# A change to a kernel

A Trainium2 kernel in raw Bass. Each change is traced through the code before it is run; then its result is given, and at the end why.

## The inputs

From the reference program:

~~~python
kernel_name = 'mk_cond_seq_d4_seqx_r4_95fc21'
~~~

The reference program's inputs, by name, type and shape:

~~~text
x: float32 [8, 512, 256]
itok_B_34_63: int32 [8]
fside_Bx16xSxS_0: float32 [8, 16, 512, 512]
itok_B_0_15: int32 [8]
condB_theta: float32 [8]
condB_phi: float32 [8]
mask_Bx1xSxS_bk0: bool [8, 1, 512, 512]
L0_cond_W_ada: float32 [256, 512]
L0_cond_b_ada: float32 [512]
L0_cond_Wq: float32 [256, 256]
L0_cond_bq: float32 [256]
L0_cond_Wk: float32 [256, 256]
L0_cond_bk: float32 [256]
L0_cond_Wv: float32 [256, 256]
L0_cond_bv: float32 [256]
L0_cond_Wo: float32 [256, 256]
L0_cond_bo: float32 [256]
L0_cond_W1: float32 [256, 1024]
L0_cond_b1: float32 [1024]
L0_cond_W2: float32 [1024, 256]
L0_cond_b2: float32 [256]
L0_cond_g2: float32 [256]
L0_cond_beta2: float32 [256]
L1_cond_down_W: float32 [64, 256]
L1_cond_down_b: float32 [64]
L1_cond_up_W: float32 [256, 64]
L1_cond_up_b: float32 [256]
L1_cond_expert_W: float32 [16, 64, 64]
L1_cond_expert_b: float32 [16, 64]
L1_cond_domain_emb: float32 [16, 64]
L1_cond_ln_gamma: float32 [256]
L1_cond_ln_beta: float32 [256]
L3_cond_down_W: float32 [64, 256]
L3_cond_down_b: float32 [64]
L3_cond_up_W: float32 [256, 64]
L3_cond_up_b: float32 [256]
L3_cond_expert_W: float32 [16, 64, 64]
L3_cond_expert_b: float32 [16, 64]
L3_cond_domain_emb: float32 [16, 64]
L3_cond_ln_gamma: float32 [256]
L3_cond_ln_beta: float32 [256]
~~~

## The kernel

This version passes the check below. Parts that the changes do not touch are left out, as marked.

~~~python
from contextlib import ExitStack
import numpy as np
import concourse.bass as bass
from concourse import mybir
F32 = mybir.dt.float32
BF16 = mybir.dt.bfloat16
F32R = mybir.dt.float32r
I32 = mybir.dt.int32
U8 = mybir.dt.uint8
ALU = mybir.AluOpType
ACT = mybir.ActivationFunctionType
P = 128
B, S, D, H, HD, F = 8, 512, 256, 16, 16, 1024
A, E = 64, 16
QT = S // P
DC = D // P
# ... lines 17 to 62 left out
        self.sem, self.per, self.ahead = sem, per, ahead
# ... lines 64 to 77 left out
def setup_programs(nc, ctx, d, v, k, bank, w_ada):
    def sb(name, shape, dt=F32):
        return ctx.enter_context(nc.sbuf_tensor(name, shape, dt))
    def sem(name):
        return ctx.enter_context(nc.semaphore(name))
# ... lines 83 to 108 left out
    def angles(dve):
# ... lines 110 to 116 left out
        link(dve.tensor_scalar(tokf[:, 1], tokf[:, 0], 0.01, None, ALU.mult))
        link(dve.tensor_copy(tokf[:, 2], tokf[:, 0]))
        for part in (64.0, 32.0, 4.0):
            link(dve.scalar_tensor_tensor(tokf[:, 3], tokf[:, 1], -part, tokf[:, 2], ALU.mult, ALU.add))
            link(dve.tensor_copy(tokf[:, 2], tokf[:, 3]))
        link(dve.scalar_tensor_tensor(tokf[:, 3], tokf[:, 2], 0.01, tokf[:, 1], ALU.mult, ALU.add))
        link(dve.tensor_scalar(tokf[:, 1], tokf[:, 3], 4000.0, None, ALU.mult))
        link(dve.tensor_scalar(arg[:, 0], tokf[:, 1], freq[:, 0:1], None, ALU.mult))
        link(dve.tensor_scalar(arg[:, 1], tokf[:, 1], freq[:, 0:1], None, ALU.mult))
        link(dve.scalar_tensor_tensor(turns[:], arg, 1.0 / (2.0 * np.pi), quarter[:], ALU.mult, ALU.add))
        link(dve.tensor_scalar(turns[:], turns[:], 12582912.0, None, ALU.add))
        link(dve.tensor_scalar(turns[:], turns[:], -12582912.0, None, ALU.add))
        for part in TWO_PI_PARTS:
            link(dve.scalar_tensor_tensor(arg, turns[:], -part, arg, ALU.mult, ALU.add))
        link(dve.scalar_tensor_tensor(arg, quarter[:], 2.0 * np.pi, arg, ALU.mult, ALU.add))
        dve.tensor_scalar(arg, arg, 3.1415925, -3.1415925, ALU.min, ALU.max).then_inc(sines, 1)
    def domains(dve):
# ... lines 134 to 137 left out
        link(dve.tensor_scalar(k["domf"][:, 3], k["domf"][:, 2], -1.0, 1.0, ALU.mult, ALU.add))
    def rotations(dve):
        dve.wait_ge(sines, 2)
        for i in range(2):
            link(dve.tensor_scalar(rotp[:, i], k["trig"][:, 5 - i], pairs[:, 1:2], None, ALU.mult))
            link(dve.scalar_tensor_tensor(k["rot"][:, i], k["trig"][:, 3 - i], pairs[:, 0:1], rotp[:, i],
                                          ALU.mult, ALU.add))
    def modulation(dve):
        dve.wait_ge(ada_done, 1)
        for c in range(4):
            link(dve.tensor_scalar(k["ada"][:, c], ada_ps[:, c], b_ada[:, c:c + 1], 1.0 if c < DC else 0.0,
                                   ALU.add, ALU.add))
# ... lines 150 to 206 left out
def attention_block(nc, d, v, k, x1_dram, pieces_dram):
    with ExitStack() as ctx:
# ... lines 209 to 212 left out
        def sem(name):
            return ctx.enter_context(nc.semaphore(name))
# ... lines 215 to 297 left out
        first_loads = [(xin[:], v["x"][:, 0], x_in.sem)] + [(dst, src, early_in) for dst, src in early]
        first_loads += [(mraw[:], v["mask"][:, 0], mask_in.sem)] + [(dst, src, weights_in) for dst, src in later]
# ... lines 300 to 308 left out
        def read_of(use, b):
# ... lines 310 to 312 left out
            count = dict(XT=xt_done, Q=proj_done, K=proj_done, V=vst_done, O=normed, C=cont_done, W=x1_done)[what]
            if what in "QK":
                i = 2 * i + "QK".index(what)
            return count.sem, count.at(b - back, i + 1)
        @block.sync
        def _(sp):
            setup["load"](sp)
            for m, (dst, src, arrived) in enumerate(first_loads):
                sp.dma_start(dst, src).then_inc(arrived, 16)
# ... lines 322 to 339 left out
            def store_pieces(b, c, first=False):
# ... lines 341 to 343 left out
                for qk in range(2):
                    sp.wait_ge(cut_done.sem, cut_done.at(b, 2 * c + qk + 1))
                    apart(sp, sp_apart)
                    for i, n in enumerate((3, 3, 2)):
                        src = pieces[:, qk, i:i + 1].to_broadcast([P, n, S]) if qk == 0 else pieces[:, qk, 0:n]
                        sp.dma_start(pieces_dram[qk, c, 3 * i:3 * i + n].rearrange("i p t -> p i t"), src
                                     ).then_inc(pieces_out[c][qk].sem, 16)
            def load_stack(b, c, qk, first=False):
# ... lines 352 to 356 left out
                src = pieces_dram[qk, c].rearrange("i (e h) t -> (i e) h t", e=HD)
                sp.dma_start((stack_q, stack_k)[qk][:, c * HC:(c + 1) * HC], src).then_inc(stack_in[c].sem, 16)
# ... lines 359 to 364 left out
            def load_first_stack(qk, heads, arrived):
                sp.wait_ge(pieces_out[0][qk].sem, pieces_out[0][qk].at(-1, 48))
                src = pieces_dram[qk, 0].rearrange("i (e h) t -> (i e) h t", e=HD)
                sp.dma_start((stack_q, stack_k)[qk][:, heads], src[:, heads]).then_inc(arrived, 16)
# ... lines 369 to 429 left out
        def _(pe):
# ... lines 431 to 457 left out
            def turn(b, n):
# ... lines 459 to 543 left out
            def iteration(b, first=False, last=False):
                banks = SpareBanks("last" if last else "middle")
                for n in range(STEPS):
# ... lines 547 to 554 left out
                    turn(b, n)
# ... lines 556 to 601 left out
        def _(dve):
# ... lines 603 to 607 left out
            def add_bias(b, n):
# ... lines 609 to 615 left out
                dve.tensor_tensor_reduce(out=prob[:, n % NT, :], in0=s_bank[n % 3][:, :],
                                         in1=bias[:, h % NB, t, :], scale=-1.0, scalar=3e38,
                                         op0=ALU.add, op1=ALU.min, accum_out=nmax[:, n % NT:n % NT + 1]
                                         ).then_inc(biased.sem, 1)
            def take_turned(b, n):
                h, t = n // QT, n % QT
                dve.wait_ge(turned.sem, turned.at(b, n + 1))
                dve.wait_ge(weighed.sem, weighed.at(b, h // G - (h % G == 0)))
                dve.tensor_copy(pt[:, pt_slot(h), :, t * P:(t + 1) * P],
                                t_bank[n % 2][:, :].rearrange("p (c q) -> p c q", c=QT)).then_inc(evac[1].sem, 1)
# ... lines 626 to 644 left out
            def normalise(b, banks=None):
                dve.wait_ge(std_done.sem, std_done.at(b, 1))
                link(dve.reciprocal(rstd[:], std[:]))
                for t in range(QT):
                    last = dve.tensor_scalar(xin[:, t], xin[:, t] if banks is None else first_tile(banks, t), mv[:, t, 0:1], rstd[:, t:t + 1],
                                             ALU.subtract, ALU.mult)
                last.then_inc(xhat_done.sem, 1)
            def low_parts(b):
                for c in range(DC):
                    dve.wait_ge(xth_done.sem, xth_done.at(b, c + 1))
                    dve.wait_ge(xt_done.sem, xt_done.at(b, c + 1))
                    dve.tensor_tensor(xtl[:, c], xt[:, c], xth[:, c], ALU.subtract).then_inc(xtl_done.sem, 1)
            def spare_use(banks, m, b, first=False):
# ... lines 658 to 664 left out
                elif what == "XT":
# ... lines 666 to 672 left out
                    dve.tensor_scalar(xt[:, i], s[:, :], scale, shift, ALU.mult, ALU.add).then_inc(xt_done.sem, 1)
                elif what == "V":
                    if i == 0 and not first:
                        dve.wait_ge(val_done.sem, val_done.at(b - 1, NG))
                    for t in range(2):
                        last = dve.tensor_tensor(vst[:, 2 * i + t], s[:, t * D:(t + 1) * D], bv[:], ALU.add)
                    last.then_inc(vst_done.sem, 1)
                elif what == "O":
                    o = s[:, :].rearrange("p (t j e) -> p t j e", t=QT, j=G)
                    link(dve.reciprocal(rsum[:], o[:, :, :, HD:HD + 1]))
                    dve.tensor_tensor(con[:, :, i * G * HD:(i + 1) * G * HD].rearrange("p t (j e) -> p t j e", j=G),
                                      o[:, :, :, 0:HD], rsum[:].to_broadcast([P, QT, G, HD]), ALU.mult
                                      ).then_inc(normed.sem, 1)
                elif what == "W":
                    dve.wait_ge(res_done.sem, res_done.at(b - back - 1, 1))
                    dve.wait_ge(x1_out.sem, x1_out.at(b - back, 0))
                    dve.scalar_tensor_tensor(x1[:, i], s[:, :], vec["bo"][:, i:i + 1], xres[:, i],
                                             ALU.add, ALU.add).then_inc(x1_done.sem, 1)
            def iteration(b, first=False, last=False):
                banks = SpareBanks("last" if last else "middle")
                for n in range(STEPS + 1):
# ... lines 694 to 697 left out
                    if n - 1 in DVE_TAKES:
                        take_turned(b, n - 1)
# ... lines 700 to 713 left out
            def cut(u):
# ... lines 715 to 717 left out
                high, mid, low = (pieces[:, u % 2, i, :] for i in range(3))
                if u >= 2:
                    link(dve.tensor_copy(high, proj[:, u % 2]))
                    link(dve.tensor_tensor(rest[:], proj[:, u % 2], high, ALU.subtract))
                    link(dve.tensor_copy(mid, rest[:]))
                    dve.tensor_tensor(low, rest[:], mid, ALU.subtract).then_inc(cut_done.sem, 1)
                    dve.wait_ge(cut_done.sem, cut_done.at(-1, u + 1))
                else:
                    dve.tensor_copy(high, proj[:, u % 2]).then_inc(piece_made, 1)
                    dve.wait_ge(piece_made, 3 * u + 1)
                    link(dve.tensor_tensor(rest[:], proj[:, u % 2], high, ALU.subtract))
                    dve.tensor_copy(mid, rest[:]).then_inc(piece_made, 1)
                    dve.wait_ge(piece_made, 3 * u + 2)
                    dve.tensor_tensor(low, rest[:], mid, ALU.subtract).then_inc(piece_made, 1)
# ... lines 732 to 746 left out
            for m, name in enumerate(("wq", "wk")):
                dve.wait_ge(w_high, m + 1)
                dve.tensor_tensor(wl[name], w[name], wh[name], ALU.subtract).then_inc(w_low, 1)
            dve.tensor_scalar(bq_scaled[:], vec["bq"], HD ** -0.5, None, ALU.mult).then_inc(bq_made, 1)
# ... lines 751 to 757 left out
            dve.tensor_tensor(wl["wv"], w["wv"], wh["wv"], ALU.subtract).then_inc(w_low, 1)
# ... lines 759 to 771 left out
        def _(act):
# ... lines 773 to 777 left out
            def take_turned(b, n):
                h, t = n // QT, n % QT
                act.wait_ge(turned.sem, turned.at(b, n + 1))
                act.wait_ge(weighed.sem, weighed.at(b, h // G - (h % G == 0)))
                act.copy(pt[:, pt_slot(h), :, t * P:(t + 1) * P],
                         t_bank[n % 2][:, :].rearrange("p (c q) -> p c q", c=QT)).then_inc(evac[0].sem, 1)
# ... lines 784 to 786 left out
            def high_parts(b):
                act.wait_ge(vst_done.sem, vst_done.at(b - 1, 2))
                for c in range(DC):
                    act.wait_ge(xt_done.sem, xt_done.at(b, c + 1))
                    act.copy(xth[:, c], xt[:, c]).then_inc(xth_done.sem, 1)
# ... lines 792 to 796 left out
            def take_context(b, g):
                act.wait_ge(weighed.sem, weighed.at(b, g + 1))
                act.wait_ge(normed.sem, normed.at(b, g))
                act.copy(osb[:], o_bank[:, :]).then_inc(o_out.sem, 1)
            def spare_use(banks, m, b, first=False):
# ... lines 802 to 806 left out
                if what == "C":
                    act.copy(cont[:, i], s[:, :]).then_inc(cont_done.sem, 1)
# ... lines 809 to 815 left out
            def iteration(b, first=False, last=False):
                banks = SpareBanks("last" if last else "middle")
                for n in range(STEPS + 1):
# ... lines 819 to 822 left out
                    if n > 0 and n - 1 not in DVE_TAKES:
                        take_turned(b, n - 1)
# ... lines 825 to 846 left out
            for name in ("wq", "wk"):
                act.copy(wh[name], w[name]).then_inc(w_high, 1)
            act.wait_ge(weights_in, 16 * len(later))
            act.copy(wh["wv"], w["wv"]).then_inc(w_high, 1)
# ... lines 851 to 860 left out
        def _(pool):
# ... lines 862 to 867 left out
            def cut(b, u):
# ... lines 869 to 872 left out
                high, mid, low = (pieces[:, qk, i, :] for i in range(3))
                apart(pool, pool_apart)
                link(b, pool.tensor_scalar(high, proj[:, u % 2], 1.0, 0.0, ALU.mult, ALU.add))
                link(b, pool.tensor_tensor(rest[:], proj[:, u % 2], high, ALU.subtract))
                apart(pool, pool_apart)
                link(b, pool.tensor_scalar(mid, rest[:], 1.0, 0.0, ALU.mult, ALU.add))
                pool.tensor_tensor(low, rest[:], mid, ALU.subtract).then_inc(cut_done.sem, 1)
                pool.wait_ge(cut_done.sem, cut_done.at(b, u + 1))
            def copy_values(b, g, first=False):
# ... lines 882 to 886 left out
                for t in range(QT):
                    last = pool.tensor_scalar(val[:, t, G * g:G * (g + 1), 0:HD],
                                              vst[:, t, G * HD * g:G * HD * (g + 1)].rearrange("p (j e) -> p j e", j=G),
                                              1.0, 0.0, ALU.mult, ALU.add)
                last.then_inc(val_done.sem, 1)
            def early_mask_term(b, t, first=False):
# ... lines 893 to 899 left out
                pool.tensor_scalar(
                    mterm_early[:, t, :], mraw[:, t, :], MASKED, 0.0, ALU.mult, ALU.add
                ).then_inc(early_term.sem, 1)
            def late_mask_term(b, t, first=False):
# ... lines 904 to 907 left out
                pool.tensor_scalar(
                    mterm_late[:, t, :], mraw[:, t, :], MASKED, 0.0, ALU.mult, ALU.add
                ).then_inc(late_term.sem, 1)
            def mask_bias(b, h):
# ... lines 912 to 919 left out
                pool.tensor_tensor(bias[:, h % NB, tiles], bias[:, h % NB, tiles], mterm[:, tiles], ALU.add
                                   ).then_inc(masked.sem, 1)
            def split_first_layer(step):
# ... lines 923 to 926 left out
                else:
                    pool.wait_ge(k["w1_made"], 1)
                    pool.tensor_tensor(w1l, w1_raw, w1h, ALU.subtract).then_inc(k["w1_made"], 1)
            def split_second_layer():
# ... lines 931 to 937 left out
                pool.tensor_tensor(w2l[:], w2_raw, w2h[:], ALU.subtract).then_inc(made, 1)
            def split_conditions():
# ... lines 940 to 947 left out
                for l in range(2):
                    for r in range(2):
                        last = pool.tensor_tensor(dwl[:, l, :, r], k["down_w"][:, l], dwh[:, l, :, r], ALU.subtract)
                last.then_inc(made, 1)
                pool.tensor_tensor(uwl[:], k["up_w"], uwh[:], ALU.subtract).then_inc(made, 1)
# ... lines 953 to 955 left out
            def mix_experts(step):
# ... lines 957 to 959 left out
                if step < 2:
# ... lines 961 to 964 left out
                    mix_link(step + 1, pool.tensor_tensor(
                        wid[rows], unit, domf[rows, None, 3, :, None].to_broadcast([A, 2, B, A]), ALU.mult))
                elif step == 2:
                    pool.wait_ge(k["chosen"], 16 * B)
                    mix_link(3, pool.tensor_tensor(wsel, expert_w, domf[:, None, 2, :, None].to_broadcast([P, 2, B, A]),
                                                   ALU.mult))
                else:
                    mix_link(4, pool.tensor_tensor(expert_w, wsel, wid, ALU.add))
                    mix_link(5, pool.tensor_tensor(bsel[:], expert_b, domf[:, None, 2].to_broadcast([P, 2, B]), ALU.mult))
                    pool.tensor_tensor(k["expert_b"][:], bsel[:], domain_emb, ALU.add).then_inc(k["mix_step"], 1)
            def keep_residual(b, first=False):
# ... lines 976 to 979 left out
                pool.tensor_scalar(xres[:], xt[:], 1.0, 0.0, ALU.mult, ALU.add).then_inc(res_done.sem, 1)
# ... lines 981 to 1028 left out
def network_block(nc, d, v, k, x1_dram):
    with ExitStack() as ctx:
        def sb(name, shape, dt=F32):
            return ctx.enter_context(nc.sbuf_tensor(name, shape, dt))
        def sem(name):
            return ctx.enter_context(nc.semaphore(name))
# ... lines 1035 to 1038 left out
        turn = sb("turn", [P, 3, DC, B])
# ... lines 1040 to 1042 left out
        x2 = sb("x2", [P, DC, S])
        x4 = sb("x4", [P, DC, S])
        xh = sb("xh", [P, 3, QT, D])
        feat, hh, hl = k["xt"], k["xth"], k["xtl"]
# ... lines 1047 to 1049 left out
        x24h, x24l = (sb(n, [P, 2, DC, S], F32R) for n in ("x24h", "x24l"))
# ... lines 1051 to 1059 left out
        bank = [ctx.enter_context(nc.psum_tensor(f"bank{i}", [P, 512], F32)) for i in range(8)]
        def count(name, per, made=0):
            return Count(sem(name), per, -made)
        def wait(eng, signal, j, n):
            value = signal.at(j, n)
            if value > 0:
                eng.wait_ge(signal.sem, value)
        x1t_in = Count(k["x1t_in"], 16, -16)
        x1r_in, stored = count("x1r_in", 16), count("stored", 16)
        to_t = [count(f"to_t{i}", 1, made=int(i == 0)) for i in range(3)]
        bn_done = [count(f"bn_done{i}", 1, made=int(i == 0)) for i in range(3)]
        stat_done = [count(f"stat_done{i}", 1, made=int(i == 0)) for i in range(3)]
        std_done = [count("std_done0", 1, made=1)]
        shifted = [None] + [count(f"shifted{i}", 1) for i in (1, 2)]
        rstd_done = [count(f"rstd_done{i}", 1, made=int(i == 0)) for i in range(3)]
        norm_done = [count(f"norm_done{i}", 1, made=int(i == 0)) for i in range(3)]
        to_f = [count(f"to_f{i}", 1, made=int(i == 0)) for i in range(2)]
        feat_done = [count(f"feat_done{i}", DC, made=DC * int(i == 0)) for i in range(2)]
        hh_done, hl_done = count("hh_done", DC, made=DC), count("hl_done", DC, made=DC)
        w1_done = count("w1_done", FC, made=FIRST_F)
# ... lines 1080 to 1086 stand in the diff
        down_done = [count(f"down_done{i}", 1) for i in range(2)]
        gelu_done = [count(f"gelu_done{i}", 2) for i in range(2)]
        hid_done = [count(f"hid_done{i}", 1) for i in range(2)]
        ew_done = [count(f"ew_done{i}", 3) for i in range(2)]
        expert_done = [count(f"expert_done{i}", 1) for i in range(2)]
        exw_done = [count(f"exw_done{i}", 2) for i in range(2)]
        exo_done = [count(f"exo_done{i}", 1) for i in range(2)]
        up_done = [count(f"up_done{i}", 1) for i in range(2)]
        x3_done = [count(f"x3_done{i}", DC) for i in range(2)]
        scaled, out_made = count("scaled", 1), count("out_made", 1)
        eps_set, half_set = sem("eps_set"), sem("half_set")
        minus_half = sb("minus_half3", [P, QT])
        w2_in = k["w2_in"]
        EH, ET = S // 2, QT // 2
        end_x24 = [(x24h[:, 0], x24l[:, 0]), (gh[:, 0:DC], gh[:, DC:2 * DC])]
        end_hid, end_exo, end_wide = (hid[:, 0], gl[:, 0]), (exo[:, 0], gl[:, 1]), (wide[:, 0], g[:, 2])
        end_feat, end_x4 = g[:, 0:DC], k["big"][:, 2, 0:DC]
        end_x3 = k["big"][:, 3].rearrange("p (l c) s -> p l c s", l=2)
        end_xh = (xh[:, 0], k["big"][:, 2, DC:2 * DC].rearrange("p i (u d) -> p (i u) d", d=D))
        end_res = x3[:, 0].rearrange("p c (u d) -> p (c u) d", d=D)
        end_stats, end_mv = sb("end_stats", [P, 2, QT, 6]), sb("end_mv", [P, 2, QT, 2])
        end_std, end_rstd = sb("end_std", [P, 2, QT]), sb("end_rstd", [P, 2, QT])
        end_high, end_low, end_down, end_gelu, end_hidden, end_expert, end_wided, end_exod, end_up, end_sum, end_tok, \
            end_shifted, end_root, end_norm = (sem("end_" + n) for n in (
                "high", "low", "down", "gelu", "hidden", "expert", "wided", "exod", "up", "sum", "tok", "shifted", "root",
# ... lines 1112 to 1117 stand in the diff
        def nth(l, h):
            return 2 * l + h + 1
        dve_apart = sem("dve_apart3")
        pool_apart = sem("pool_apart3")
# ... lines 1122 to 1130 stand in the diff
            return not isinstance(j, int) or 0 <= j - lag < B
        def features(tokens, i):
            return tokens.rearrange("p (f c) -> p c f", c=DC) if i == 2 else tokens.rearrange("p (c f) -> p c f", c=DC)
        def halves(tokens):
            return tokens.rearrange("p (c f) -> p c f", c=DC)
        @block.sync
        def _(sp):
            def load(j, buf, arrived, used):
                wait(sp, used, j - 1, used.per)
                if j == B - 1:
                    sp.wait_ge(k["x1_last"], 16)
                apart(sp, sp_apart)
# ... lines 1143 to 1149 left out
            def iteration(j):
                if on(j, -2) and j >= 0:
                    load(j + 2, x1t, x1t_in, to_t[0])
                if on(j, 0):
                    load(j, x1r[:], x1r_in, x2_done)
                if on(j, 3) and j - 3 < B - 2:
# ... lines 1156 to 1167 left out
                if h == 0:
                    store(B - 2)
            wait(sp, stored, B - 2, 16)
            sp.wait_ge(end_stored, 32)
        @block.tensor
        def _(pe):
            ident = k["ident"]
            T_BANK = (6, 2, 4)
            def to_tokens(j, i, src, ready):
                wait(pe, ready, j, ready.per)
                if i == 0:
                    wait(pe, x3_done[1], j - 4, DC)
# ... lines 1180 to 1186 stand in the diff
                    for c in range(DC):
                        at = (t % 2) * D + c * P
                        last = pe.transpose(bank[T_BANK[i] + t // 2][:, at:at + P], src[:, c, t * P:(t + 1) * P],
                                            ident[:])
                last.then_inc(to_t[i].sem, 1)
            def to_features(j, i):
                wait(pe, norm_done[i], j, 1)
                if i == 0:
                    wait(pe, x4_done, j - 3, DC)
                for c in range(DC):
                    at = slice(c * P, (c + 1) * P) if i == 0 else slice(c, D, DC)
# ... lines 1198 to 1231 left out
            def down(j, l, at=None):
                wait(pe, low_done[l], j, DC)
                wait(pe, high_done[l], j, DC)
                wait(pe, norm_done[0], j + (l + 2), 1)
                parts = [(w, c, x) for c in range(DC) for w, x in ((dwh, x24h), (dwh, x24l), (dwl, x24h))]
# ... lines 1237 to 1239 left out
                                     start=(n == 0), stop=(n == len(parts) - 1))
                last.then_inc(down_done[l].sem, 1)
            def expert(j, l, at=None):
                wait(pe, hid_done[l], j, 1)
                wait(pe, ew_done[l], j, 3)
                for n, w in enumerate((ewh, ewl)):
                    last = pe.matmul(bank[6 + l if at is None else at][:, :], w[:, l].rearrange("p r a -> p (r a)"),
                                     hid[:, l, :],
                                     start=(n == 0), stop=(n == 1))
                last.then_inc(expert_done[l].sem, 1)
            def up(j, l, at=None):
# ... lines 1251 to 1257 stand in the diff
                    for n, w in enumerate((uwh, uwl)):
                        last = pe.matmul(bank[at + c][:, :], w[:, l, c * P:(c + 1) * P], exo[:, l, :],
                                         start=(n == 0), stop=(n == 1))
                last.then_inc(up_done[l].sem, 1)
            def iteration(j):
                if on(j, 2):
                    to_tokens(j - 2, 1, x3[:, 0], x3_done[0])
                for n in range(2 * FC):
                    if on(j, 0) and n >= FC:
                        second_layer(j, n - FC)
                    elif j > 0 and on(j, 0) or j == 0 and n >= FIRST_F:
                        first_layer(j, n)
                    if n == 0 and on(j, 3):
                        to_tokens(j - 3, 2, x3[:, 1], x3_done[1])
                    if n == TOKENS_AT and on(j, -1):
                        to_tokens(j + 1, 0, x1t, x1t_in)
                    if n == TO_ROTATE_AT and on(j, 2):
                        to_features(j - 2, 1)
                    if n == INPUT_AT and on(j, -1):
                        to_features(j + 1, 0)
                    for l in range(2):
                        if on(j, 1 + l):
                            if n == DOWN_AT:
                                down(j - (1 + l), l)
                            if n == EXPERT_AT:
                                expert(j - (1 + l), l)
                            if n == UP_AT + l:
# ... lines 1285 to 1293 left out
            def last_down(l, h):
                pe.wait_ge(end_high, DC * nth(l, h))
                pe.wait_ge(end_low, DC * nth(l, h))
                high, low = (x[:, :, cols(h)] for x in end_x24[l])
                parts = [(w, c, x) for c in range(DC) for w, x in ((dwh, high), (dwh, low), (dwl, high))]
                for n, (w, c, x) in enumerate(parts):
                    last = pe.matmul(bank[END_A[h]][:, 0:EH], w[:, l, c].rearrange("p r a -> p (r a)"), x[:, c],
                                     start=(n == 0), stop=(n == len(parts) - 1))
                last.then_inc(end_down, 1)
            def last_expert(l, h):
                pe.wait_ge(end_hidden, nth(l, h))
                wait(pe, ew_done[l], z, 3)
                for n, w in enumerate((ewh, ewl)):
                    last = pe.matmul(bank[END_A[h]][:, 0:EH], w[:, l].rearrange("p r a -> p (r a)"), end_hid[l][:, cols(h)],
                                     start=(n == 0), stop=(n == 1))
                last.then_inc(end_expert, 1)
            def last_up(l, h):
                pe.wait_ge(end_exod, nth(l, h))
                for c in range(DC):
                    for n, w in enumerate((uwh, uwl)):
                        last = pe.matmul(bank[END_A[h]][:, c * EH:(c + 1) * EH], w[:, l, c * P:(c + 1) * P],
                                         end_exo[l][:, cols(h)], start=(n == 0), stop=(n == 1))
                last.then_inc(end_up, 1)
            def last_tokens(l, h):
                pe.wait_ge(end_sum, DC * nth(l, h))
                if l == 0:
                    wait(pe, x2_done, z, DC)
                for t in range(ET):
                    for c in range(DC):
                        tok = h * EH + t * P
                        last = pe.transpose(bank[END_B[h]][:, t * D + c * P:t * D + (c + 1) * P],
                                            end_x3[:, l, c, tok:tok + P], ident[:])
                last.then_inc(end_tok, 1)
            def last_features(h):
                pe.wait_ge(end_norm, nth(0, h))
                for c in range(DC):
                    for t in range(ET):
                        last = pe.transpose(bank[END_A[h]][:, c * EH + t * P:c * EH + (t + 1) * P],
                                            end_xh[0][:, ET * h + t, c:D:DC], ident[:])
                last.then_inc(end_back, 1)
            to_tokens(y - 1, 2, x3[:, 1], x3_done[1])
            to_tokens(y, 1, x3[:, 0], x3_done[0])
# ... lines 1336 to 1354 left out
            to_tokens(y, 2, x3[:, 1], x3_done[1])
# ... lines 1356 to 1360 left out
        def _(dve):
# ... lines 1362 to 1367 left out
            def low_part(j):
                wait(dve, x2_done, j, DC)
                for c in range(DC):
                    wait(dve, high_done[0], j, c + 1)
                    dve.tensor_tensor(x24l[:, 0, c], x2[:, c], x24h[:, 0, c], ALU.subtract
                                      ).then_inc(low_done[0].sem, 1)
            def turn_link(n, ins):
                ins.then_inc(turn_made, 1)
                dve.wait_ge(turn_made, n)
            def turn_coefficients():
                cos, sin = k["rot"][:, 0], k["rot"][:, 1]
                gamma, beta = k["gamma_f"], k["beta_f"]
                dve.wait_ge(k["late_in"], 16)
                dve.tensor_scalar(turn_part[:, 0], sin, beta[:, 1:2], None, ALU.mult)
                turn_link(1, dve.tensor_scalar(turn_part[:, 1], sin, beta[:, 0:1], -1.0, ALU.mult, ALU.mult))
                for c in range(DC):
                    dve.tensor_scalar(turn[:, 0, c], cos, gamma[:, c:c + 1], None, ALU.mult)
                    dve.tensor_scalar(turn[:, 1, c], sin, gamma[:, 1 - c:2 - c], (1.0, -1.0)[c], ALU.mult, ALU.mult)
                    last = dve.scalar_tensor_tensor(turn[:, 2, c], cos, beta[:, c:c + 1], turn_part[:, c], ALU.mult, ALU.add)
# ... lines 1387 to 1399 stand in the diff
                dve.tensor_tensor(hid[A:P, l], wide[A:P, l], hid[A:P, l], ALU.subtract
                                  ).then_inc(hid_done[l].sem, 1)
            def expert_low(j, l):
                wait(dve, exw_done[l], j, 2)
                dve.tensor_tensor(exo[A:P, l], wide[A:P, l], exo[A:P, l], ALU.subtract
                                  ).then_inc(exo_done[l].sem, 1)
            def add(ready, j, n, pbank, c, bias, resid, dst, done):
                wait(dve, ready, j, n)
                dve.scalar_tensor_tensor(dst[:, c], bank[pbank][:, :], bias[:, c:c + 1], resid[:, c],
# ... lines 1409 to 1414 stand in the diff
            def take_network(j, c):
                if c == 0:
                    wait(dve, x1r_in, j, 16)
                    wait(dve, x3_done[0], j - 1, DC)
                add(w2_done, j, c + 1, c, c, k["b2"], x1r, x2, x2_done)
            def tile(i, t):
                return bank[(6, 2, 4)[i] + t // 2][:, (t % 2) * D:(t % 2 + 1) * D]
            def statistics(j, i):
                wait(dve, to_t[i], j, 1)
                for t in range(QT):
                    last = dve.bn_stats(stats[:, i, t], tile(i, t))
                last.then_inc(bn_done[i].sem, 1)
# ... lines 1427 to 1431 left out
                if i > 0:
                    wait(dve, stat_done[i], j, 1)
                    apart(dve, dve_apart)
                    dve.tensor_scalar(std[:, i], mv[:, i, :, 1], EPS, None, ALU.add).then_inc(shifted[i].sem, 1)
            def normalise(j, i):
# ... lines 1437 to 1442 left out
                for t in range(QT):
                    last = dve.tensor_scalar(features(xh[:, i, t], i), halves(tile(i, t)), mv[:, i, t, 0:1],
                                             rstd[:, i, t:t + 1], ALU.subtract, ALU.mult)
                last.then_inc(norm_done[i].sem, 1)
            def iteration(j):
                if on(j, 2):
                    statistics(j - 2, 1)
                for n in range(2 * FC):
                    if n < FC and on(j, 0):
                        gelu_high(j, n)
                    if n == 0 and on(j, 3):
# ... lines 1454 to 1459 stand in the diff
                        turn_coefficients()
# ... lines 1461 to 1469 stand in the diff
                            if n == DOWN_AT:
                                hidden_low(j - (1 + l), l)
                            if n == EXPERT_AT:
                                expert_low(j - (1 + l), l)
                if on(j, 1):
                    take_up(j - 1, 0)
                if on(j, 0):
                    take_network(j, 0)
                if on(j, 2):
                    take_up(j - 2, 1)
                if on(j, 0):
# ... lines 1481 to 1483 left out
            for j in range(0, 3):
                iteration(j)
            for j in range(3, B - 1):
                iteration(j)
            iteration(B - 1)
            y, z = B - 2, B - 1
            steps = [0]
            def link(ins):
                steps[0] += 1
                ins.then_inc(end_step, 1)
                dve.wait_ge(end_step, steps[0])
# ... lines 1495 to 1509 stand in the diff
                dve.tensor_tensor(dst, end_wide[l][A:P, cols(h)], dst, ALU.subtract).then_inc(end_hidden, 1)
            def last_expert_low(l, h):
                dve.wait_ge(end_wided, 2 * nth(l, h))
                dst = end_exo[l][A:P, cols(h)]
                dve.tensor_tensor(dst, end_wide[l][A:P, cols(h)], dst, ALU.subtract).then_inc(end_exod, 1)
# ... lines 1515 to 1520 stand in the diff
            def last_statistics(l, h):
                dve.wait_ge(end_tok, nth(l, h))
                for t in range(ET):
                    last = dve.bn_stats(end_stats[:, l, ET * h + t], bank[END_B[h]][:, t * D:(t + 1) * D])
                link(last)
                for t in range(ET):
                    last = dve.bn_aggr(end_mv[:, l, ET * h + t], end_stats[:, l, ET * h + t])
                link(last)
                dve.tensor_scalar(end_std[:, l, ET * h:ET * (h + 1)], end_mv[:, l, ET * h:ET * (h + 1), 1], EPS, None, ALU.add
                                  ).then_inc(end_shifted, 1)
            def last_normalise(l, h):
                dve.wait_ge(end_root, nth(l, h))
                for t in range(ET):
                    last = dve.tensor_scalar(features(end_xh[l][:, ET * h + t], 2 * l), halves(bank[END_B[h]][:, t * D:(t + 1) * D]),
                                             end_mv[:, l, ET * h + t, 0:1], end_rstd[:, l, ET * h + t:ET * h + t + 1],
                                             ALU.subtract, ALU.mult)
                last.then_inc(end_norm, 1)
            def last_output(h):
                dve.wait_ge(end_norm, nth(1, h))
                tiles = end_res[:, ET * h:ET * (h + 1)]
                gamma, beta = (k[n][:, None, :].to_broadcast([P, ET, D]) for n in ("gamma", "beta"))
                link(dve.tensor_tensor(tiles, end_xh[1][:, ET * h:ET * (h + 1)], gamma, ALU.mult))
                dve.tensor_tensor(tiles, tiles, beta, ALU.add).then_inc(end_out, 1)
            def shift_of_last():
                wait(dve, rstd_done[2], y, 1)
                dve.scalar_tensor_tensor(std[:, 2], mv[:, 2, :, 0], -1.0, rstd[:, 2], ALU.mult, ALU.mult
                                         ).then_inc(stat_done[2].sem, 1)
            def output_before_last():
                wait(dve, norm_done[2], y, 1)
                wait(dve, stored, y - 1, 16)
                gamma, beta = (k[n][:, None, :].to_broadcast([P, QT, D]) for n in ("gamma", "beta"))
                link(dve.tensor_tensor(res[:], xh[:, 2], gamma, ALU.mult))
                dve.tensor_tensor(res[:], res[:], beta, ALU.add).then_inc(out_made.sem, 1)
# ... lines 1554 to 1567 left out
            take_turned(y)
# ... lines 1569 to 1594 left out
        def _(act):
            def gelu(j, f):
                wait(act, w1_done, j, f + 1)
                if f >= NGT:
                    wait(act, gl_done, j, f - NGT + 1)
                    wait(act, gh_done, j, f - NGT + 1)
                else:
                    wait(act, gl_done, j - 1, f + NGT + 1)
                act.activation(g[:, f % NGT], bank[f % 2][:, :], ACT.Gelu_apprx_sigmoid, bias=k["b1"][:, f:f + 1]
                               ).then_inc(g_done.sem, 1)
            def high_part(j):
                for c in range(DC):
                    wait(act, x2_done, j, c + 1)
                    act.copy(x24h[:, 0, c], x2[:, c]).then_inc(high_done[0].sem, 1)
            def turned_high(j):
# ... lines 1610 to 1616 stand in the diff
                    act.activation(dst[:, l], bank[6 + l if at is None else at][:, :], ACT.Gelu, bias=k["down_b"][:, l:l + 1]
                                   ).then_inc(gelu_done[l].sem, 1)
            def expert_high(j, l, at=None):
                wait(act, expert_done[l], j, 1)
                wait(act, exo_done[l], j - 1, 1)
                for dst in (exo, wide):
                    act.activation(dst[:, l], bank[6 + l if at is None else at][:, :], ACT.Identity,
                                   bias=k["expert_b"][:, l, bass.ds(j, 1)]).then_inc(exw_done[l].sem, 1)
            def deviation(j, i):
                wait(act, stat_done[i], j, 1)
                act.activation(std[:, i], mv[:, i, :, 1], ACT.Sqrt, bias=eps[:, 0:1]).then_inc(std_done[i].sem, 1)
            def network_input(j):
                wait(act, to_f[0], j, 1)
                wait(act, x4_done, j - 3, DC)
                for dst, done in ((hh, hh_done), (feat, feat_done[0])):
# ... lines 1632 to 1634 left out
            def rotation_input(j):
                wait(act, to_f[1], j, 1)
                act.wait_ge(turn_made, 2)
                wait(act, hl_done, j + 2, DC)
                for c in range(DC):
                    act.activation(feat[:, c], bank[2 + c][:, :], ACT.Identity, bias=turn[:, 2, c, j:j + 1],
                                   scale=turn[:, 0, c, j:j + 1]).then_inc(feat_done[1].sem, 1)
            def iteration(j):
                for n in range(2 * FC):
                    if n < FC and on(j, 0) and (j > 0 or n >= FIRST_F):
                        gelu(j, n)
                    if n == 1 and on(j, 1):
                        high_part(j - 1)
                    if n == DEVIATION3_AT and on(j, -1):
                        deviation(j + 1, 0)
                    if n == TO_ROTATE_AT and on(j, 2):
# ... lines 1651 to 1656 stand in the diff
                        if on(j, 1 + l):
                            if n == DOWN_AT:
                                hidden(j - (1 + l), l)
                            if n == EXPERT_AT:
                                expert_high(j - (1 + l), l)
            act.wait_ge(eps_set, 1)
            act.wait_ge(k["late_in"], 16)
            for j in range(0, 3):
                iteration(j)
            for j in range(3, B - 1):
                iteration(j)
            iteration(B - 1)
            y, z = B - 2, B - 1
            def last_high(h):
                for c in range(DC):
# ... lines 1672 to 1680 stand in the diff
                    act.activation(dst[:, cols(h)], bank[END_A[h]][:, 0:EH], ACT.Gelu, bias=k["down_b"][:, l:l + 1]
                                   ).then_inc(end_gelu, 1)
            def last_expert_high(l, h):
                act.wait_ge(end_expert, nth(l, h))
                for dst in (end_exo[l], end_wide[l]):
                    act.activation(dst[:, cols(h)], bank[END_A[h]][:, 0:EH], ACT.Identity,
                                   bias=k["expert_b"][:, l, z:z + 1]).then_inc(end_wided, 1)
            def last_rotation_input(h):
                act.wait_ge(end_back, h + 1)
                for c in range(DC):
                    act.activation(end_feat[:, c, cols(h)], bank[END_A[h]][:, c * EH:(c + 1) * EH], ACT.Identity,
                                   bias=turn[:, 2, c, z:z + 1], scale=turn[:, 0, c, z:z + 1]).then_inc(end_feats, 1)
            def normalise_before_last():
# ... lines 1694 to 1696 left out
                    last = act.activation(features(xh[:, 2, t], 2), halves(bank[4 + t // 2][:, (t % 2) * D:(t % 2 + 1) * D]), ACT.Identity,
                                          bias=std[:, 2, t:t + 1], scale=rstd[:, 2, t:t + 1])
                last.then_inc(norm_done[2].sem, 1)
            last_high(0)
            last_high(1)
            last_hidden(0, 0)
            last_hidden(0, 1)
            last_expert_high(0, 0)
            last_expert_high(0, 1)
            rotation_input(y)
            turned_high(y)
# ... lines 1708 to 1716 stand in the diff
            last_expert_high(1, 1)
            normalise_before_last()
        @block.gpsimd
        def _(pool):
            def gelu_low(j, f):
                wait(pool, gh_done, j, f + 1)
                if f == 0:
                    wait(pool, w2_done, j - 1, DC)
                pool.tensor_tensor(gl[:, f], g[:, f % NGT], gh[:, f], ALU.subtract).then_inc(gl_done.sem, 1)
            def network_low(j):
                for c in range(DC):
                    wait(pool, feat_done[0], j, c + 1)
                    pool.tensor_tensor(hl[:, c], feat[:, c], hh[:, c], ALU.subtract).then_inc(hl_done.sem, 1)
            def expert_parts(j, l):
# ... lines 1731 to 1738 left out
                pool.tensor_tensor(ewl[:, l], ew[:, l], ewh[:, l], ALU.subtract).then_inc(ew_done[l].sem, 1)
# ... lines 1740 to 1742 left out
            def output(j):
                wait(pool, norm_done[2], j, 1)
                wait(pool, stored, j - 1, 16)
                pool.tensor_tensor(res[:], xh[:, 2], k["gamma"][:, None, :].to_broadcast([P, QT, D]), ALU.mult
                                   ).then_inc(scaled.sem, 1)
                wait(pool, scaled, j, 1)
                pool.tensor_tensor(res[:], res[:], k["beta"][:, None, :].to_broadcast([P, QT, D]), ALU.add
                                   ).then_inc(out_made.sem, 1)
            def iteration(j):
                for n in range(2 * FC):
                    if n == 0:
                        if j == 1:
                            pool.wait_ge(k["mix_step"], 6)
                        for l in range(2):
                            if on(j, 1 + l):
                                expert_parts(j - (1 + l), l)
                    if n < FC and on(j, 0):
                        gelu_low(j, n)
                    for i in (1, 2):
                        if n == INVERSE_AT[i] and on(j, NORM_LAG[i]):
                            inverse_root(j - NORM_LAG[i], i)
                    if n == INPUT_AT and on(j, -1):
                        network_low(j + 1)
                    if n == 8 and on(j, 3):
# ... lines 1767 to 1774 left out
            def last_root(l, h):
                pool.wait_ge(end_shifted, nth(l, h))
# ... lines 1777 to 1791 left out
def build(nc, d):
    v = load_layouts(d)
    x1_dram = nc.dram_tensor("x1_dram", [B, P, DC, S], F32, kind="Internal").ap()
    pieces_dram = nc.dram_tensor("pieces_dram", [2, DC, NP8, P, S], BF16, kind="Internal").ap()
# ... lines 1796 to 1877 left out
~~~

## The check

Each version is built for the chip and then run in the instruction-level simulator with its race detector on. The run must end, and the outputs must be finite and agree with the reference within bounds. A version can fail by a data race, a semaphore race, a deadlock, NaN or inf, wrong values, a read of memory that it has not written, or a refusal by the build. The simulator fills memory that was never written with NaN and refuses most reads of bytes that still belong to an earlier tile. The race detector takes semaphore waits and drains, with what follows from them, as order. Queue order serves between TensorE's matmuls and transposes, except in the row-tile case below; on another engine it does not order a compute instruction's write after an earlier compute instruction's read, whatever the distance. It also counts as data races, when nothing orders them, two engines on one PSUM bank and 32-partition quadrant, reads included; two matmuls from different row tiles of one tiling mode into one bank and quadrant; and two Pool instructions in which different Q7 cores both read or both write the same 16 partitions, the cores being counted from each operand's start partition. A wait on an engine's compute instruction covers its earlier compute instructions. Most reads of SBUF or PSUM bytes last written under another tensor's name are refused, padding included.

## Change 1, to the kernel above

~~~diff
--- before.py
+++ after.py
@@ -1080,7 +1080,7 @@
         g_done, gh_done, gl_done = count("g_done", FC, made=FIRST_F), count("gh_done", FC), count("gl_done", FC)
         w2_done = count("w2_done", DC)
         x2_done = count("x2_done", DC)
-        turn_made = sem("turn_made")
+        turn_made, x4_kept = sem("turn_made"), count("x4_kept", DC)
         x4_done = count("x4_done", DC)
         high_done = [count(f"high_done{i}", DC) for i in range(2)]
         low_done = [count(f"low_done{i}", DC) for i in range(2)]
@@ -1112,6 +1112,7 @@
                 "norm"))
         end_back, end_feats, end_x4_done, end_out, end_stored, end_step = (
             sem("end_" + n) for n in ("back", "feats", "x4", "out", "stored", "step"))
+        end_turned = sem("end_turned")
         END_A, END_B = (6, 7), (0, 1)
         def cols(h):
             return slice(h * EH, (h + 1) * EH)
@@ -1122,9 +1123,9 @@
         sp_apart = sem("sp_apart3")
         assert nc.sbuf_bytes_remaining >= TOP - AT_PARTS
         block = ctx.enter_context(nc.Block())
-        TOKENS_AT, STATISTICS3_AT, NORMALISE3_AT, DEVIATION3_AT, INPUT_AT = 3, 5, 7, 8, 10
-        TO_ROTATE_AT, ROTATE_AT, DOWN_AT, EXPERT_AT, UP_AT = 7, 9, 11, 13, 14
-        TURN_AT = 8
+        TOKENS_AT, STATISTICS3_AT, NORMALISE3_AT, DEVIATION3_AT, INPUT_AT = 3, 5, 8, 8, 10
+        TO_ROTATE_AT, ROTATE_AT, DOWN_AT, EXPERT_AT, UP_AT = 6, 8, 11, 13, 14
+        TURN_AT, TURNED_LOW_AT, KEEP_AT = 7, 8, 9
         NORM_LAG = (-1, 2, 3)
         INVERSE_AT = (None, 1, 2)
         def on(j, lag):
@@ -1180,7 +1181,7 @@
                 elif i == 1:
                     wait(pe, feat_done[0], j + 2, DC)
                 elif j == B - 2:
-                    wait(pe, norm_done[2], j - 1, 1)
+                    wait(pe, x4_kept, j, DC)
                 else:
                     wait(pe, x3_done[0], j + 1, DC)
                 for t in range(QT):
@@ -1251,7 +1252,7 @@
                 at = (4, 6)[l] if at is None else at
                 wait(pe, exo_done[l], j, 1)
                 if l == 0:
-                    wait(pe, norm_done[2], j - 2, 1)
+                    wait(pe, x4_kept, j - 1, DC)
                 elif at is None:
                     wait(pe, exo_done[0], j + 1, 1)
                 for c in range(DC):
@@ -1387,13 +1388,14 @@
                 turn_link(2, last)
             def take_turned(j):
                 wait(dve, feat_done[1], j, DC)
-                for c in range(DC):
-                    dve.scalar_tensor_tensor(x4[:, c], bank[3 - c][:, :], turn[:, 1, c, j:j + 1], feat[:, c], ALU.mult, ALU.add
-                                             ).then_inc(x4_done.sem, 1)
+                wait(dve, norm_done[2], j - 1, 1)
+                for c in range(DC):
+                    dve.scalar_tensor_tensor(bank[4 + c][:, :], bank[3 - c][:, :], turn[:, 1, c, j:j + 1], feat[:, c],
+                                             ALU.mult, ALU.add).then_inc(x4_done.sem, 1)
             def turned_low(j):
                 for c in range(DC):
                     wait(dve, high_done[1], j, c + 1)
-                    dve.tensor_tensor(x24l[:, 1, c], x4[:, c], x24h[:, 1, c], ALU.subtract
+                    dve.tensor_tensor(x24l[:, 1, c], bank[4 + c][:, :], x24h[:, 1, c], ALU.subtract
                                       ).then_inc(low_done[1].sem, 1)
             def hidden_low(j, l):
                 wait(dve, gelu_done[l], j, 2)
@@ -1409,6 +1411,8 @@
                                          ALU.add, ALU.add).then_inc(done.sem, 1)
             def take_up(j, l, at=None):
                 at = (4, 6)[l] if at is None else at
+                if l == 1:
+                    wait(dve, x4_kept, j, DC)
                 for c in range(DC):
                     add(up_done[l], j, 1, at + c, c, k["up_b"][:, l], (x2, x4)[l], x3[:, l],
                         x3_done[l])
@@ -1454,6 +1458,8 @@
                         statistics(j - 3, 2)
                     if n == STATISTICS3_AT and on(j, -1):
                         statistics(j + 1, 0)
+                    if n == TURN_AT and on(j, 2):
+                        take_turned(j - 2)
                     if n == 2 and on(j, 1):
                         low_part(j - 1)
                     if n == ROTATE_AT and j == 1:
@@ -1461,9 +1467,7 @@
                     for m, i in ((3, 1), (4, 2), (NORMALISE3_AT, 0)):
                         if n == m and on(j, NORM_LAG[i]):
                             normalise(j - NORM_LAG[i], i)
-                    if n == TURN_AT and on(j, 2):
-                        take_turned(j - 2)
-                    if n == ROTATE_AT and on(j, 2):
+                    if n == TURNED_LOW_AT and on(j, 2):
                         turned_low(j - 2)
                     for l in range(2):
                         if on(j, 1 + l):
@@ -1495,15 +1499,15 @@
             def last_turned(h):
                 dve.wait_ge(end_feats, DC * (h + 1))
                 for c in range(DC):
-                    dve.scalar_tensor_tensor(end_x4[:, c, cols(h)], bank[END_A[h]][:, (1 - c) * EH:(2 - c) * EH],
+                    dve.scalar_tensor_tensor(bank[END_B[h]][:, c * EH:(c + 1) * EH], bank[END_A[h]][:, (1 - c) * EH:(2 - c) * EH],
                                              turn[:, 1, c, z:z + 1], end_feat[:, c, cols(h)], ALU.mult, ALU.add
-                                             ).then_inc(end_x4_done, 1)
+                                             ).then_inc(end_turned, 1)
             def last_low(l, h):
-                src = (x2, end_x4)[l]
-                for c in range(DC):
-                    dve.wait_ge(end_high, DC * (nth(l, h) - 1) + c + 1)
+                for c in range(DC):
+                    dve.wait_ge(end_high, DC * nth(l, h) if l == 1 else DC * (nth(l, h) - 1) + c + 1)
+                    src = x2[:, c, cols(h)] if l == 0 else bank[END_B[h]][:, c * EH:(c + 1) * EH]
                     high, low = (x[:, c, cols(h)] for x in end_x24[l])
-                    dve.tensor_tensor(low, src[:, c, cols(h)], high, ALU.subtract).then_inc(end_low, 1)
+                    dve.tensor_tensor(low, src, high, ALU.subtract).then_inc(end_low, 1)
             def last_hidden_low(l, h):
                 dve.wait_ge(end_gelu, 2 * nth(l, h))
                 dst = end_hid[l][A:P, cols(h)]
@@ -1515,6 +1519,8 @@
             def last_take(l, h):
                 dve.wait_ge(end_up, nth(l, h))
                 for c in range(DC):
+                    if l == 1:
+                        dve.wait_ge(end_x4_done, DC * h + c + 1)
                     dve.scalar_tensor_tensor(end_x3[:, l, c, cols(h)], bank[END_A[h]][:, c * EH:(c + 1) * EH],
                                              k["up_b"][:, l, c:c + 1], (x2, end_x4)[l][:, c, cols(h)], ALU.add, ALU.add
                                              ).then_inc(end_sum, 1)
@@ -1610,7 +1616,12 @@
                 wait(act, down_done[1], j - 1, 1)
                 for c in range(DC):
                     wait(act, x4_done, j, c + 1)
-                    act.copy(x24h[:, 1, c], x4[:, c]).then_inc(high_done[1].sem, 1)
+                    act.copy(x24h[:, 1, c], bank[4 + c][:, :]).then_inc(high_done[1].sem, 1)
+            def keep_turned(j):
+                wait(act, x3_done[1], j - 1, DC)
+                for c in range(DC):
+                    wait(act, low_done[1], j, c + 1)
+                    act.copy(x4[:, c], bank[4 + c][:, :]).then_inc(x4_kept.sem, 1)
             def hidden(j, l, at=None):
                 wait(act, down_done[l], j, 1)
                 for dst in (hid, wide):
@@ -1651,6 +1662,8 @@
                         rotation_input(j - 2)
                     if n == ROTATE_AT and on(j, 2):
                         turned_high(j - 2)
+                    if n == KEEP_AT and on(j, 2):
+                        keep_turned(j - 2)
                     if n == INPUT_AT and on(j, -1):
                         network_input(j + 1)
                     for l in range(2):
@@ -1672,9 +1685,13 @@
                     wait(act, x2_done, z, c + 1)
                     act.copy(end_x24[0][0][:, c, cols(h)], x2[:, c, cols(h)]).then_inc(end_high, 1)
             def last_rotated(h):
-                for c in range(DC):
-                    act.wait_ge(end_x4_done, DC * h + c + 1)
-                    act.copy(end_x24[1][0][:, c, cols(h)], end_x4[:, c, cols(h)]).then_inc(end_high, 1)
+                act.wait_ge(end_turned, DC * (h + 1))
+                for c in range(DC):
+                    act.copy(end_x24[1][0][:, c, cols(h)], bank[END_B[h]][:, c * EH:(c + 1) * EH]).then_inc(end_high, 1)
+            def last_kept(h):
+                act.wait_ge(end_low, DC * nth(1, h))
+                for c in range(DC):
+                    act.copy(end_x4[:, c, cols(h)], bank[END_B[h]][:, c * EH:(c + 1) * EH]).then_inc(end_x4_done, 1)
             def last_hidden(l, h):
                 act.wait_ge(end_down, nth(l, h))
                 for dst in (end_hid[l], end_wide[l]):
@@ -1708,9 +1725,12 @@
             last_rotation_input(0)
             last_rotation_input(1)
             last_rotated(0)
+            keep_turned(y)
             last_rotated(1)
             hidden(y, 1, at=2)
             expert_high(y, 1, at=2)
+            last_kept(0)
+            last_kept(1)
             last_hidden(1, 0)
             last_hidden(1, 1)
             last_expert_high(1, 0)
~~~

### Trace

1. The hunks, in order.
 - Semaphores: `x4_kept` is a Count of DC=2 per item, with nothing made beforehand. `end_turned` is a plain semaphore.
 - Schedule: NORMALISE3_AT 7→8, TO_ROTATE_AT 7→6, ROTATE_AT 9→8, TURN_AT 8→7. TURNED_LOW_AT=8 and KEEP_AT=9 are new.
 - PE: `to_tokens(y,2)` and `up(j,0)` (banks 4,5) now wait for `x4_kept` instead of `norm_done[2]`.
 - DVE: `take_turned` writes banks 4,5 instead of `x4` and waits `norm_done[2]` of j-1. `turned_low` reads banks 4,5. `take_up(j,1)` waits `x4_kept`. In the loop, `take_turned` moves ahead of the normalise calls.
 - DVE tail: `last_turned` writes bank END_B[h] (0,1), `last_low(1,h)` reads it, and `last_take(1,h)` waits `end_x4_done`.
 - ACT: `turned_high` reads banks 4,5. `keep_turned` copies them to `x4`. `last_rotated` reads END_B and `last_kept` copies it to `end_x4`. The calls are placed in loop and tail.

2. Operand legality. `take_turned` has in0 = `bank[3 - c]` (PSUM), in1 = `feat` (SBUF), an SBUF pointer scalar, and an fp32 PSUM output. The Trainium skill's PSUM page allows VectorE one PSUM tensor input and 4-byte writes, and both hold. `turned_low` and `last_low(1,h)` have one PSUM input and one SBUF input. The ACT copies read PSUM, which is legal. DVE writes do not touch has_written; PE transposes and matmuls with `start` follow there later, so no seed is expected.

3. Is the old content of banks 4,5 free when `take_turned(j)` writes? Iteration J=2 runs `take_turned(0)`: `norm_done[2]` at (-1,1) is 0, which `wait` skips. The last reader is `take_up(0,0)` at the end of J=1, on the same DVE; queue order is no cover for write after read. The chain is: `x3_done[0]` → PE `to_tokens(0,1)` → `norm_done[1]` → `to_features(0,1)` → `to_f[1]` → ACT `rotation_input(0)` → `feat_done[1]`, on which `take_turned(0)` waits. Ordered. J=5 runs `take_turned(3)`: PE `to_tokens(2,2)` at n=0 filled the banks, and `normalise(2,2)` at n=4 read them and raised `norm_done[2]`, which is waited for. Ordered.

4. Inside the new chain at J=5, does any bank meet two engines at once? ACT reads bank 4 after `x4_done` reaches c+1=1 of the item, while DVE works on bank 5, reading bank 2. DVE `turned_low` c=0 waits `high_done[1]` 1, so ACT's read of bank 4 is over. ACT `keep_turned` c=0 waits `low_done[1]` 1, so DVE's read of bank 4 is over while DVE may be on bank 5. At c=1 the same waits stand with count 2. The DVE read after its own write of bank 4+c is ordered through `x4_done` and `high_done`.

5. Who writes 4,5 next? PE `up(4,0)` at n=14 of J=5 waits `x4_kept` (3, DC), raised after both copies, each behind `low_done[1]`. Dropping `norm_done[2]` of item 2 loses nothing, since `take_turned(3)` waited for it. In J=1, `up(0,0)` asks item -1, value 0; no earlier turned item exists. `to_tokens(3,2)` at J=6 waits `x3_done[0]` of item 4, behind that `up`. Closed.

6. The `x4` buffer: `keep_turned(3)` waits `x3_done[1]` of item 2, so `take_up(2,1)` has read it. `take_up(3,1)` waits `x4_kept` (3, 2) before reading. For item 0 the first wait is 0 and the buffer is new. Closed.

7. Banks 2,3 and `feat`: `network_input` and `to_features(.,0)` still wait `x4_done` of j-3. The increment still sits on the instruction that reads both, and now comes earlier. Closed.

8. Could the new slots deadlock in the loop? ACT at n=6 waits PE `to_features` at n=6, which waits DVE normalise at n=3. DVE at n=7 takes `gelu_high(7)`, needing ACT's gelu at n=7, which follows rotation at 6; then `take_turned` needs rotation and its own n=4 normalise. DVE at n=8 runs normalise for i=0, whose deviation is on ACT at n=8 ahead of `turned_high`, fed by DVE statistics at n=5. `turned_high` needs DVE n=7. `turned_low` needs ACT n=8, and `keep_turned` at n=9 needs DVE n=8. PE `to_features(J+1,0)` at n=10 needs DVE n=8. `turn_coefficients` stays at DVE n=8 of J=1, before the first rotation at J=2. No cycle.

9. Tail for y=6. `take_turned(6)` waits `norm_done[2]` of item 5. PE starts the tail with `to_tokens(5,2)`, then `to_tokens(6,1)`. The DVE lines just before `take_turned(y)`, where `normalise(5,2)` would stand, are left out, so its place cannot be checked. ACT's `keep_turned(6)` needs `x3_done[1]` of item 5, done in J=7, and `low_done[1]` of item 6. It sits after `last_rotated(0)`, which waits `last_turned(0)`; the old `last_rotated(0)` waited on that DVE work too. `take_up(6,1)` depends on ACT `expert_high(6,1)`, later in ACT order than both rotations, so its new wait adds no cycle.
 Bank choice in the left-out `up(y,1)`: whichever it is, it follows `exo_done[1]`, hence ACT `expert_high(y,1)`, hence the earlier `keep_turned(y)`. `to_tokens(6,2)` waits `x4_kept` (6,2), which also implies `norm_done[2]` of item 5. Closed.

10. END_B for z. `last_turned(h)` overwrites bank h, last read by `last_normalise(0,h)`. The chain `end_norm` → `last_features(h)` → `end_back` → ACT → `end_feats` orders it. Both column halves share one bank, so per-c signals would collide. The code waits for whole halves: ACT on `end_turned` 2 or 4; DVE `last_low(1,0)` on `end_high` 2*3=6, and h=1 on 8. ACT supplies 4 from `last_high`, then 6 and 8 from `last_rotated`. ACT `last_kept` waits `end_low` 6 and 8. PE `last_tokens(1,h)` waits `end_sum`, behind `last_take(1,h)`, whose c=1 waits `end_x4_done` 2h+2. So no two engines share bank h at once.

11. Could ACT stall at `last_kept(0)`? It needs `last_low(1,0)`, needed before by `last_down(1,0)` and thus by `last_hidden(1,0)`, the next ACT group. The call order of DVE's tail is left out, but DVE work before `last_low(1,0)` could not have relied on later ACT groups. `last_take(1,h)` needs `last_kept(h)`, which precedes `last_hidden(1,0)` in ACT order. No cycle. `end_x4` now comes from ACT, under the same `k["big"]` name, and its reader waits per c.

12. Weighing. No fault follows from the printed lines. The riskiest new access is DVE's write of banks 4,5 in `take_turned`, closed by `wait(dve, norm_done[2], j - 1, 1)`, with `wait(pe, x4_kept, j - 1, DC)` guarding the exit. The residual risk is the left-out DVE tail order before `take_turned(y)`, which would show as a deadlock. The forecast is a pass.

Verdict before the run: it passes the check (chance of passing: 85 in 100).

### Result

The version passed the check.

## Why change 1 passed

A near version failed with a data race:

~~~text
RaceCondition: Single-core race (core 0)
WRITE(bank4) without proper synchronization with prior op READ(bank4) which is DVE instruction #1945, but this WRITE is only synchronized with DVE instructions through #1943.
Prior Instruction I-10270 : DVE TensorScalarPtr wait:S[scaled]>=4 out=[dt.float32@xh_set+2048:[[3072, 128], [1, 2], [2, 128]]] in=[dt.float32@bank4_set:[[512, 128], [1, 256]], dt.float32@mv3_set+16:[[24, 128], [1, 1]], dt.float32@rstd3_set+8:[[12, 128], [1, 1]]] op0=AluOpType.subtract reverse0=False op1=AluOpType.mult reverse1=False apply_transpose=False is_tensor_scalar_addr=False is_scalar_tensor_tensor=False is_tensor_tensor_scan=False negate_second_output=False 
[cut]
~~~

From that version to this one:

~~~diff
--- before.py
+++ after.py
@@ -1126,5 +1126,5 @@
         TOKENS_AT, STATISTICS3_AT, NORMALISE3_AT, DEVIATION3_AT, INPUT_AT = 3, 5, 8, 8, 10
         TO_ROTATE_AT, ROTATE_AT, DOWN_AT, EXPERT_AT, UP_AT = 6, 8, 11, 13, 14
-        TURN_AT, TURNED_LOW_AT = 7, 8
+        TURN_AT, TURNED_LOW_AT, KEEP_AT = 7, 8, 9
         NORM_LAG = (-1, 2, 3)
         INVERSE_AT = (None, 1, 2)
@@ -1389,4 +1389,5 @@
             def take_turned(j):
                 wait(dve, feat_done[1], j, DC)
+                wait(dve, norm_done[2], j - 1, 1)
                 for c in range(DC):
                     dve.scalar_tensor_tensor(bank[4 + c][:, :], bank[3 - c][:, :], turn[:, 1, c, j:j + 1], feat[:, c],
@@ -1662,8 +1663,8 @@
                     if n == ROTATE_AT and on(j, 2):
                         turned_high(j - 2)
+                    if n == KEEP_AT and on(j, 2):
+                        keep_turned(j - 2)
                     if n == INPUT_AT and on(j, -1):
                         network_input(j + 1)
-                    if n == INPUT_AT and on(j, 2):
-                        keep_turned(j - 2)
                     for l in range(2):
                         if on(j, 1 + l):
~~~

The easiest place to break is `take_turned`, which now writes `bank[4 + c]`. Earlier on the same DVE queue, `normalise` of the previous item with i=2 reads banks 4 and 5 through `tile(i, t)`. The check's rule decides: queue order on DVE does not order a write after an earlier read. `feat_done[1]` comes through the other chain, normalise with i=1, `to_features`, `rotation_input`, and so covers nothing of the i=2 reads that follow. The line `wait(dve, norm_done[2], j - 1, 1)` does cover them, because `last.then_inc(norm_done[i].sem, 1)` in `normalise`, here with i=2, stands on the last tile read.

The near version lacks that line. Its message names the read: #1945, a subtract-and-multiply of 256 columns of bank4 into `xh_set+2048`, with `mv3_set+16`. That is tile 0 of `normalise` with i=2. The write is ordered only through #1943. The message does not print the writer; it is likely the bank4 write of `take_turned`. The other differing lines only move `keep_turned` ahead of `network_input`, and its reads of the banks wait for `low_done[1]` in both versions.

Before the change `take_turned` wrote `x4`, so these bank reads had no such DVE write behind them.

On a chip. No chip run of this version is shown, and a pass in the simulator leaves that open.

The trace in hindsight. The forecast was right. Step 3 decided it, with step 12 naming the same wait that the near version lacks.

Step 8 has one false statement: "`turn_coefficients` stays at DVE n=8 of J=1". Its condition is `n == ROTATE_AT and j == 1`, and ROTATE_AT went from 9 to 8, so the call moved from n=9 to n=8. The conclusion holds, since `rotation_input` first runs at J=2.

Step 9 rested on the left-out DVE lines before `take_turned(y)` and said so; its remark on `up(y,1)` needed no bank number. Step 11 inferred DVE's left-out tail order. The pass settles both deadlock doubts for the simulator.

To carry over. When a DVE result moves from SBUF into a PSUM bank that an earlier DVE instruction reads, look for a semaphore wait that covers that very read. A wait on a chain started by an earlier DVE instruction does not cover it under this check.
